# A change to a kernel

A Trainium2 kernel in raw Bass. Each change is traced through the code before it is run; then its result is given, and at the end why.

## The inputs

From the reference program:

~~~python
kernel_name = 'mk_perceiver_d2_seqx_r4_f1c90a'
~~~

The reference program's inputs, by name, type and shape:

~~~text
x: float32 [8, 64, 512]
ctx_1024: float32 [8, 1601, 256]
mask_BxS2_bf1: bool [8, 1601]
L0_xattn_Wq: float32 [512, 512]
L0_xattn_bq: float32 [512]
L0_xattn_Wk: float32 [256, 512]
L0_xattn_bk: float32 [512]
L0_xattn_Wv: float32 [256, 512]
L0_xattn_bv: float32 [512]
L0_xattn_Wkv_dca: float32 [256, 1024]
L0_xattn_bkv_dca: float32 [1024]
L0_xattn_qn_w: float32 [32]
L0_xattn_qn_b: float32 [32]
L0_xattn_kn_w: float32 [32]
L0_xattn_kn_b: float32 [32]
L0_xattn_kn_dca_w: float32 [32]
L0_xattn_kn_dca_b: float32 [32]
L0_xattn_Wo: float32 [512, 512]
L0_xattn_bo: float32 [512]
L0_attn_W_Q: float32 [16, 128, 512]
L0_attn_W_K: float32 [16, 128, 512]
L0_attn_W_V: float32 [16, 128, 512]
L0_attn_W_O: float32 [16, 512, 128]
L0_ffn_gate_w: float32 [8, 512]
L0_ffn_w_up: float32 [1408, 512]
L0_ffn_w_gate: float32 [1408, 512]
L0_ffn_w_down: float32 [512, 1408]
L0_ffn_up_A: float32 [8, 16, 512]
L0_ffn_up_B: float32 [8, 1408, 16]
L0_ffn_gate_A: float32 [8, 16, 512]
L0_ffn_gate_B: float32 [8, 1408, 16]
L0_ffn_down_A: float32 [8, 16, 1408]
L0_ffn_down_B: float32 [8, 512, 16]
L1_xattn_Wq: float32 [512, 2048]
L1_xattn_Wk: float32 [256, 1024]
L1_xattn_Wv: float32 [256, 1024]
L1_xattn_Wo: float32 [2048, 512]
L1_attn_w_qkv: float32 [2560, 512]
L1_attn_w_o: float32 [512, 2048]
L1_ffn_w_up: float32 [1024, 512]
L1_ffn_w_down: float32 [512, 1024]
~~~

## The kernel

This version passes the check below. Parts that the changes do not touch are left out, as marked.

~~~python
from contextlib import ExitStack
import numpy as np
import concourse.bass as bass
import concourse.mybir as mybir
F32 = mybir.dt.float32
F32R = mybir.dt.float32r
BF16 = mybir.dt.bfloat16
U8 = mybir.dt.uint8
U32 = mybir.dt.uint32
ALU = mybir.AluOpType
ACT = mybir.ActivationFunctionType
AX = mybir.AxisListType
P = 128
B, S, D = 8, 64, 512
T = B * S // P
DC = D // P
# ... lines 17 to 21 left out
LN_EPS = 1e-5
def spread(ap, n):
    return ap.unsqueeze(2).broadcast_to([ap.shape[0], ap.shape[1], n])
class Stage:
    held = []
    def __init__(self, nc, name):
        self.nc, self.name, self.stack = nc, name, ExitStack()
# ... lines 29 to 36 left out
    def sem(self, name):
        Stage.held.append(self.nc.alloc_semaphore(f"{self.name}_{name}"))
        return Stage.held[-1]
class Bank:
    def __init__(self, st, ps, index, uses):
        self.at, self.uses = ps[:, index, :], uses
        self.full, self.free = st.sem(f"full{index}"), st.sem(f"free{index}")
# ... lines 44 to 51 left out
class Schedule:
    def __init__(self, steps):
        self.steps, self.part, self.place, self.counts = steps, None, {}, {}
    def begin(self, part):
        self.part = part
    def add(self, name, bank):
# ... lines 58 to 61 left out
        bank, n = self.place[part, name]
# ... lines 63 to 65 left out
def split(v, hi, lo, exact):
    return v.tensor_tensor(lo, exact, hi.bitcast(F32), ALU.subtract)
# ... lines 68 to 71 left out
class Link:
    def __init__(self, st, name):
        self.sem, self.n = st.sem(name), 0
# ... lines 75 to 80 left out
def sequences(ap, t):
    return ap.rearrange("p k (s b r n) -> p k s b r n", b=2, r=2, n=S)[:, :, t // 2, :, t % 2, :]
class NormTranspose:
    def __init__(self, st, c, ps, banks=(0, 1), transposed=True, apart=False):
        self.c, self.ps, self.banks, self.transposed, self.apart = c, ps, banks, transposed, apart
        self.stats = st.sb("ln_stats", [P, T, 6])
        self.meanvar = st.sb("ln_meanvar", [P, T, 2])
        self.rstd = st.sb("ln_rstd", [P, T])
        self.stats_done = st.sem("ln_stats_done")
        self.meanvar_done = st.sem("ln_meanvar_done")
        self.rstd_done = st.sem("ln_rstd_done")
        self.xn_done = st.sem("ln_xn_done")
        self.flipped = st.sem("ln_flipped")
        self.xT_done = st.sem("ln_xT_done")
    def vector(self, v):
        c = self.c
        for t in range(T + 1):
            if t < T:
                v.bn_stats(self.stats[:, t, :], c.X[:, t, :]).then_inc(self.stats_done, 1)
            if t >= 1:
                v.wait_ge(self.stats_done, t)
                v.bn_aggr(self.meanvar[:, t - 1, :], self.stats[:, t - 1, :]).then_inc(self.meanvar_done, 1)
        for t in range(T):
            v.wait_ge(self.rstd_done, 2 * t + 2)
            v.tensor_scalar(c.xn[:, t, :], c.X[:, t, :], self.meanvar[:, t, 0:1], self.rstd[:, t:t + 1],
                            ALU.subtract, ALU.mult).then_inc(self.xn_done, 1)
    def gpsimd(self, g):
        for t in range(T):
            rstd = self.rstd[:, t:t + 1]
            g.wait_ge(self.meanvar_done, t + 1)
            g.tensor_scalar(rstd, self.meanvar[:, t, 1:2], LN_EPS, None, ALU.add).then_inc(self.rstd_done, 1)
            g.wait_ge(self.rstd_done, 2 * t + 1)
            g.tensor_tensor(rstd, rstd, self.c.minus_half[:, 0:1], ALU.pow).then_inc(self.rstd_done, 1)
    def tensor(self, pe):
        c = self.c
        for t in range(T):
            pe.wait_ge(self.xn_done, t + 1)
            if t >= 2:
                pe.wait_ge(self.xT_done, t - 1)
            for k in range(DC):
                mm = pe.transpose(self.ps[:, self.banks[t % 2], k * P:(k + 1) * P],
                                  c.xn[:, t, k * P:(k + 1) * P], c.ident[:, :])
            mm.then_inc(self.flipped, 1)
    def scalar(self, act):
        c = self.c
        for t in range(T):
            act.wait_ge(self.flipped, t + 1)
            src = self.ps[:, self.banks[t % 2], :].rearrange("p (k n) -> p k n", k=DC)
            if self.apart:
                act.activation(sequences(c.xT[:, :, :], t), src.rearrange("p k (b n) -> p k b n", b=2), ACT.Copy
# ... lines 131 to 136 stand in the diff
        with nc.Block() as block:
            @block.sync
            def _(sp):
                sp.dma_start(c.X[:, :, :], x.rearrange("b s d -> (b s) d").rearrange("(t p) d -> p t d", p=P)
                             ).then_inc(loaded, 16)
                sp.dma_start(c.ident[:, :], c.tables["identity"]).then_inc(loaded, 16)
# ... lines 143 to 155 left out
class SmallSoftmax:
    def __init__(self, st, scale, mask, groups=T, keys=P):
        self.scale, self.mask, self.groups, self.keys = scale, mask, groups, keys
        self.logits = [st.sb(f"logits{i}", [P, groups, keys]) for i in range(2)]
        self.probs = [st.sb(f"probs{i}", [P, groups, keys]) for i in range(2)]
        self.rowmax = st.sb("rowmax", [P, 2, groups])
        self.rowsum = st.sb("rowsum", [P, 2, groups])
        self.scores_ready = st.sem("scores_ready")
        self.masked = st.sem("masked")
        self.max_done = st.sem("max_done")
        self.shifted = st.sem("shifted")
        self.exp_done = st.sem("exp_done")
        self.sum_done = st.sem("sum_done")
        self.inverse_done = st.sem("inverse_done")
        self.probs_ready = st.sem("probs_ready")
        self.probs_flipped = st.sem("probs_flipped")
    def vector_before_exp(self, v, bank, par, n, released=None):
        L = self.logits[par]
# ... lines 174 to 179 left out
        v.tensor_reduce(self.rowmax[:, par, :], L[:, :, :], AX.X, ALU.max).then_inc(self.max_done, 1)
# ... lines 181 to 222 left out
        ps = st.psum()
# ... lines 224 to 242 left out
def x0_queries_and_side_keys(nc, c, d, ps, qT, wkv, bk, kn, ctxT, load_context):
    with Stage(nc, "x0a") as st:
        ln = NormTranspose(st, c, ps)
        exact = st.sb("exact", [P, CC, 2, 2, 8 * HD0])
        wq = st.sb("wq", [P, DC, D])
# ... lines 248 to 271 left out
        zeroed = st.sem("zeroed")
# ... lines 273 to 278 left out
        rstd = st.sem("rstd")
        normed = st.sem("normed")
        flipped = st.sem("flipped")
# ... lines 282 to 293 left out
        with nc.Block() as block:
            @block.sync
            def _(sp):
# ... lines 297 to 308 left out
                for j in range(4):
                    rows = slice(32 * j, 32 * j + 32)
# ... lines 311 to 317 left out
            def _(g):
                ln.gpsimd(g)
                for j in range(4):
                    rows = slice(32 * j, 32 * j + 32)
# ... lines 322 to 529 left out
def x0_main_attention(nc, c, d, ps, qT, wkv, bk, kn, ctxT, y, load_context, y_loaded, load_output):
    with Stage(nc, "x0b") as st:
# ... lines 532 to 590 left out
        zeroed, ready, prepared = st.sem("zeroed"), st.sem("ready"), st.sem("prepared")
        y_hi, y_done = st.sem("y_hi"), st.sem("y_done")
        k_done, sq_done, w_made, w_done, rstd_done = (st.sem("k_done"), st.sem("sq_done"), st.sem("w_made"),
                                                      st.sem("w_done"), st.sem("rstd_done"))
# ... lines 595 to 601 left out
        apart = st.sem("apart")
# ... lines 603 to 614 left out
        with nc.Block() as block:
# ... lines 616 to 800 left out
                steps(lambda e: deviations(0, e[1], e[2]) if e[0] == "T" else None, step)
            @block.vector
            def _(v):
# ... lines 804 to 845 left out
                def step(part, seq, n):
# ... lines 847 to 904 left out
                    if f is not None:
# ... lines 906 to 908 left out
                        for j in range(4):
                            rows = slice(32 * j, 32 * j + 32)
# ... lines 911 to 922 left out
            def _(act):
                def take(seq, e):
# ... lines 925 to 942 left out
                    if e[0] == "W":
                        _, half, j = e
                        rows = 32 * chunks[j][1]
# ... lines 946 to 970 left out
                def place_queries(seq, half):
                    for j in range(4):
                        rows = slice(32 * j, 32 * j + 32)
# ... lines 974 to 1001 left out
def x0_output(nc, c, d, ps, ctxT, wo, bo, wo_loaded):
    with Stage(nc, "x0c") as st:
        projected, biased = st.sem("projected"), st.sem("biased")
        with nc.Block() as block:
# ... lines 1006 to 1014 left out
            def _(v):
                v.wait_ge(wo_loaded, 32)
                for t in range(T):
                    v.tensor_tensor(c.X[:, t, :], c.X[:, t, :], bo[:, :], ALU.add).then_inc(biased, 1)
# ... lines 1019 to 1023 left out
def self_attention_0(nc, c, d):
    with Stage(nc, "a0") as st:
        ps = st.psum()
# ... lines 1027 to 1032 left out
        xT = split_pair("xT", [P, DC, B * S])
        zT = [split_pair(f"zT{u}", [P, 2, T // 2, P]) for u in range(2)]
        zeros = st.sb("zeros", [P, P], F32R)
        qk = [[st.sb(f"qk{u}{k}", [P, B * S]) for k in range(2)] for u in range(2)]
# ... lines 1037 to 1048 stand in the diff
        z_hi, z_done = st.sem("z_hi"), st.sem("z_done")
        projected, apart = st.sem("projected"), st.sem("apart")
# ... lines 1051 to 1053 left out
        def window(h, text):
            return [(h + {"W": 1, "N": -1, "F": -1, "V": -1, "O": -2}.get(w[0], 0), w[0], int(w[1:] or 0))
                    for w in text.split()]
        EVEN = "W0 P0 N W1 W2 P1 O F S V G"
        ODD = "W0 P0 N W1 P1 P2 P3 W2 O F S V G"
# ... lines 1059 to 1065 stand in the diff
            return window(0, EVEN) + window(1, "P0 N P1 P2 P3 O F S V G") + window(2, "N O F V") + window(3, "O")
        sched = Schedule(STEPS)
        for part in ("prologue", "body", "last"):
# ... lines 1069 to 1075 stand in the diff
                    fill += 2
        def wait_free(pe, part, i, name):
# ... lines 1078 to 1092 left out
        with nc.Block() as block:
# ... lines 1094 to 1113 left out
            def _(g):
                ln.gpsimd(g)
            @block.tensor
# ... lines 1117 to 1133 stand in the diff
                            second, second_done = wait_free(pe, part, i, (off, op, 1))
                        if op == "W" and k == 0:
                            pe.wait_ge(wn_loaded[u], 48 * nth + 48)
                        if op == "G":
                            pe.wait_ge(won_loaded[u], 16 * nth + 16)
                        if op in "WG":
                            for j in range(DC):
                                src = wn[u][k][:, j * P:(j + 1) * P] if op == "W" else won[u][:, j, :]
                                mm = pe.transpose(out[:, j * P:(j + 1) * P], src, c.ident[:, :])
                            mm.then_inc(done, 1)
                        if op == "P":
# ... lines 1145 to 1149 left out
                            else:
                                for n in range(2):
                                    rows = slice((2 * (k - 2) + n) * P, (2 * (k - 2) + n) * P + P)
# ... lines 1153 to 1173 left out
                        if op == "V":
                            wait_copied(pe, part, i, (off, "F", 0))
                            pe.wait_ge(v_done, nth + 1)
                            pe.sem_inc(apart, 1)
# ... lines 1178 to 1184 left out
                        if op == "O":
# ... lines 1186 to 1188 left out
                            for t in range(T):
                                mm = matmul3(pe, ps[:, 4 + t, :], [a[:, t % 2, t // 2, :] for a in zT[u]],
# ... lines 1191 to 1207 stand in the diff
                            sm.scalar_exp(act, u, h)
                            continue
                        src, done = wait_full(act, part, i, (off, op, k))
                        if op == "W":
                            hi = wvT[0][:, :, u, :] if k == 2 else wT[u][k][0][:, :, :]
                            act.activation(hi, src.rearrange("p (j e) -> p j e", j=DC), ACT.Copy).then_inc(wT_hi, 1)
                        if op == "G":
# ... lines 1215 to 1234 left out
            def _(v):
                for sem in free:
# ... lines 1237 to 1249 stand in the diff
                                v.wait_ge(z_hi, 2 * h + (r + 1))
                                split(v, *[a[:, r, :, :].rearrange("p s n -> p (s n)") for a in zT[u]], src[:, 0:T * S]
# ... lines 1252 to 1255 left out
                        if op in "WG":
# ... lines 1257 to 1264 left out
                            split(v, hi, lo, src).then_inc(done, 1)
                            wait_copied(v, part, i, (off, op, k))
                            v.sem_inc(wT_done if op == "W" else wo_done, 1)
# ... lines 1268 to 1281 left out
        ps = st.psum()
# ... lines 1283 to 1289 left out
def ffn_routing(nc, c, d, ps, cb, mk, a0, ad, bdT):
    with Stage(nc, "fr") as st:
        ln = NormTranspose(st, c, ps)
# ... lines 1293 to 1424 left out
def ffn_hidden(nc, c, d, ps, cb, mk, a0, ad, bdT):
    with Stage(nc, "fh") as st:
# ... lines 1427 to 1435 left out
        xT = split_pair("xT", [P, DC, B * S])
# ... lines 1437 to 1439 left out
        both = [st.sb(f"both{u}", [P, B * S]) for u in range(2)]
        mixed = split_pair("mixed", [P, HT, B * S])
        low = [st.sb(f"low{s}", [P, B * S]) for s in range(2)]
        zeros = st.sb("zeros", [P, P])
        loaded = [st.sem(f"loaded{u}") for u in range(2)]
        loaded_d = [st.sem(f"loaded_d{u}") for u in range(2)]
        x_hi, x_done = st.sem("x_hi"), st.sem("x_done")
        w_hi, w_done = st.sem("w_hi"), st.sem("w_done")
# ... lines 1448 to 1454 left out
        zeroed = st.sem("zeroed")
        apart = st.sem("apart")
# ... lines 1457 to 1459 left out
        U, G, LOW = ps[:, 2, :], ps[:, 3, :], (ps[:, 4, :], ps[:, 5, :])
        def window(off, text):
            return [(off + {"W": 1, "w": 1, "L": 1, "l": 1, "A": -1}.get(w[0], 0), w[0], int(w[1:] or 0))
                    for w in text.split()]
# ... lines 1464 to 1473 left out
        for part in ("prologue", "body", "last"):
# ... lines 1475 to 1498 left out
        with nc.Block() as block:
            @block.sync
            def _(sp):
                def load(u, m):
                    rows = bass.ds(m * P, P)
# ... lines 1504 to 1621 left out
            def _(v):
# ... lines 1623 to 1631 left out
                def body(part, i, first):
                    for off, op, k in plan(part):
                        u, h = (off + 1) % 2, first + off
                        if op in "wld":
# ... lines 1636 to 1647 left out
                            v.sem_inc(wd_done if op == "d" else w_done, 1)
                        if op == "G":
                            v.wait_ge(silu_done, 2 * h + k + 3)
                            v.wait_ge(g_ready, 2 * h + k + 1)
                            v.tensor_tensor(prod[k], silu[k], G, ALU.mult).then_inc(prod_done, 1)
                            v.wait_ge(prod_done, 2 * h + k + 3)
                            v.tensor_tensor(ch[u][k], prod[k], cb[k][:, :], ALU.mult).then_inc(ch_done, 1)
                            if k == 1:
                                v.wait_ge(ch_done, 2 * h + 2)
                                if part != "prologue":
                                    v.wait_ge(mixed_done, h)
                                    v.sem_inc(apart, 1)
# ... lines 1660 to 1665 left out
                ins.then_inc(zeroed, 1)
                v.wait_ge(zeroed, 2)
                v.tensor_tensor(low[0][:, :], low[0][:, :], low[1][:, :], ALU.add).then_inc(low_done, 1)
# ... lines 1669 to 1671 left out
H1, HD1, KV1 = 16, 128, 8
# ... lines 1673 to 1676 left out
def cross_attention_1(nc, c, d):
    with Stage(nc, "x1") as st:
        ps = st.psum()
# ... lines 1680 to 1691 left out
                sp.dma_start(y[0:TAIL1, FULL, :], row[FULL * P:KEYS]).then_inc(y_loaded[j], 16)
        x1_queries(nc, c, d, ps, qz, wkT, mask8, load_context, mask_loaded)
# ... lines 1694 to 1718 stand in the diff
                for b in range(B):
                    keys = d["mask_BxS2_bf1"][b:b + 1, :]
                    sp.dma_start(mask8[KT * b:KT * b + FULL, :], keys[:, 0:FULL * P].rearrange("a (t p) -> (a t) p", p=P)
                                 ).then_inc(mask_loaded, 16)
                    sp.dma_start(mask8[KT * b + FULL:KT * b + KT, 0:TAIL1], keys[:, FULL * P:KEYS]).then_inc(mask_loaded, 16)
# ... lines 1724 to 1732 stand in the diff
                    for m in range(2):
                        for k in range(CC):
# ... lines 1735 to 1745 stand in the diff
                    mm.then_inc(q_banks[h % 2].full, 1)
            @block.scalar
# ... lines 1748 to 1779 stand in the diff
    with Stage(nc, "x1b") as st:
        LIFE, LAG_SUB, LAG_HI, LAG_LO, LAG_PV = 17, 14, 15, 16, 17
        SLOTS = LIFE + 1
        COLS = H1 * S // 2
        yv = [st.sb(f"yv{i}", [P, KT, DKV], F32R) for i in range(2)]
        yT = [st.sb(f"yT{i}", [P, CC, KEYS], F32R) for i in range(2)]
        qy = [st.sb(f"qy{i}", [P, CC, H1 * S], F32R) for i in range(2)]
# ... lines 1787 to 1789 left out
        py = st.sb("py", [P, CC, COLS])
# ... lines 1791 to 1831 left out
        apart = st.sem("apart")
# ... lines 1833 to 2114 left out
def x1_output(nc, c, d, ps, zT):
    with Stage(nc, "x1c") as st:
        G = 2
        split_pair = lambda name, shape: [st.sb(f"{name}{i}", shape, F32R) for i in ("hi", "lo")]
        wo = [st.sb(f"wo{i}", [P, G, D]) for i in range(H1 // G)]
        w2 = [split_pair(f"w{u}", [P, G, D]) for u in range(2)]
        z2 = [split_pair(f"z{u}", [P, G, B * S]) for u in range(2)]
        loaded, projected = [st.sem(f"loaded{i}") for i in range(H1 // G)], st.sem("projected")
        w_hi, z_hi, w_done, z_done = st.sem("w_hi"), st.sem("z_hi"), st.sem("w_done"), st.sem("z_done")
        used = st.sem("used")
        with nc.Block() as block:
# ... lines 2126 to 2145 left out
            def _(act):
                for i in range(H1 // G):
                    if i >= 2:
                        act.wait_ge(used, i - 1)
                    act.activation(z2[i % 2][0][:, :, :], zT[:, G * i:G * i + G, :], ACT.Copy).then_inc(z_hi, 1)
                    act.wait_ge(loaded[i], 16)
                    act.activation(w2[i % 2][0][:, :, :], wo[i][:, :, :], ACT.Copy).then_inc(w_hi, 1)
            @block.vector
            def _(v):
                for i in range(H1 // G):
                    v.wait_ge(z_hi, i + 1)
                    split(v, z2[i % 2][0][:, :, :], z2[i % 2][1][:, :, :], zT[:, G * i:G * i + G, :]).then_inc(z_done, 1)
                    v.wait_ge(w_hi, i + 1)
                    split(v, w2[i % 2][0][:, :, :], w2[i % 2][1][:, :, :], wo[i][:, :, :]).then_inc(w_done, 1)
# ... lines 2160 to 2162 left out
HR, KVR, HDR = 32, 4, 64
PAIRSR = HR // KVR // 2
def self_attention_1(nc, c, d, load_after, gpsimd_after, scalar_after):
    with Stage(nc, "a1") as st:
        ps = st.psum()
# ... lines 2168 to 2175 left out
        xT = split_pair("xT", [P, DC, B * S])
        zT = [split_pair(f"zT{u}", [P, 2, T // 2, P]) for u in range(2)]
        zeros = st.sb("zeros", [P, P], F32R)
# ... lines 2179 to 2183 left out
        qT = [st.sb(f"qT{i}", [P, B * S]) for i in range(2)]
        kT = st.sb("kT", [P, B * S])
# ... lines 2186 to 2197 stand in the diff
        z_hi, z_done = st.sem("z_hi"), st.sem("z_done")
        v_done = st.sem("v_done")
# ... lines 2200 to 2202 left out
        apart = st.sem("apart")
# ... lines 2204 to 2206 left out
        def window(off, text):
            return [(off + {"W": 1, "Q": 1, "A": 1, "F": -1, "V": -1, "O": -2}.get(w[0], 0), w[0], int(w[1:] or 0))
                    for w in text.split()]
        HEAD = "W R0 F0 F1 O G S Q N V C"
        INNER = "W R0 F0 F1 O G S Q N V"
        TAIL = "W R0 A0 F0 F1 O G A1 S"
        PAIRS = KVR * PAIRSR
# ... lines 2214 to 2226 stand in the diff
            fill = 0
            for entry in plan(part):
                for name in fills(*entry):
                    sched.add(name, fill % 4)
                    fill += 1
                if part == "body" and entry in ((2, "B", 0), (1, "Q", 0), (3, "Q", 0)):
# ... lines 2233 to 2253 left out
        with nc.Block() as block:
            @block.sync
            def _(sp):
# ... lines 2257 to 2266 left out
                def reload(u, m):
                    sp.wait_ge(wT_done, m - 1)
                    sp.sem_inc(apart, 1)
                    load_query(u, m)
                    sp.wait_ge(wo_done, m - 1)
                    sp.sem_inc(apart, 1)
# ... lines 2273 to 2275 left out
                for dst, src in ((turn, c.tables["turn"]), (cosine, c.tables["cosine"]), (sine, c.tables["sine"])):
                    sp.dma_start(dst[:, :], src).then_inc(tables_loaded, 16)
                for b in range(2):
                    sp.dma_start(causal[S * b:S * b + S, :], c.tables["causal"][S * b:S * b + S, S * b:S * b + S]
                                 ).then_inc(tables_loaded, 16)
# ... lines 2281 to 2283 left out
                with sp.Fori(0, KVR - 1) as g:
                    sp.wait_ge(kv_done, 2 * g + 2)
                    sp.sem_inc(apart, 1)
# ... lines 2287 to 2293 left out
            def _(g_):
                ln.gpsimd(g_)
                g_.wait_ge(tables_loaded, 80)
                def body(part, i, first):
                    for off, op, k in plan(part):
# ... lines 2299 to 2305 left out
                        g_.sem_inc(apart, 1)
                        g_.tensor_tensor(straight[k][:, :], src[:, :], cosine[:, :], ALU.mult).then_inc(straight_done, 1)
                steps(g_, body)
                gpsimd_after(g_)
            @block.tensor
# ... lines 2311 to 2324 stand in the diff
                        nth = (PAIRSR // 2 * i if part != "prologue" else -2) + (1 + off // 2)
# ... lines 2326 to 2331 stand in the diff
                            for j in range(DC):
                                mm = pe.transpose(out[:, j * P:(j + 1) * P], wn[u][:, j * P:(j + 1) * P], c.ident[:, :])
                            mm.then_inc(done, 1)
                        if op == "G":
                            pe.wait_ge(won_loaded[u], 16 * nth + 16)
                            pe.sem_inc(apart, 1)
                            for j in range(DC):
                                mm = pe.transpose(out[:, j * P:(j + 1) * P], won[u][:, j, :], c.ident[:, :])
                            mm.then_inc(done, 1)
                        if op == "A":
                            if k == 0:
                                pe.wait_ge(kv_loaded, 32 * g + 32)
                            pe.sem_inc(apart, 1)
                            for j in range(DC):
                                mm = pe.transpose(out[:, j * HDR:(j + 1) * HDR], wkvn[k][:, j * P:(j + 1) * P],
                                                  c.ident[0:HDR, 0:HDR])
# ... lines 2348 to 2353 stand in the diff
                                pe.wait_ge(wT_done, m + 1)
                                w = [a[:, :].rearrange("p (j e) -> p j e", j=DC) for a in wT[u]]
                            for j in range(DC):
                                mm = matmul3(pe, out, [a[:, j, :] for a in w], [a[:, j, :] for a in xT],
# ... lines 2358 to 2363 stand in the diff
                                for j in range(DC):
                                    mm = pe.matmul(out[:, n * HDR:(n + 1) * HDR], c.xT[:, j, n * P:(n + 1) * P],
# ... lines 2366 to 2370 left out
                        if op == "S":
# ... lines 2372 to 2374 left out
                            for t in range(T):
                                for half in range(2):
                                    rows = slice(HDR * half, HDR * half + HDR)
# ... lines 2378 to 2383 left out
                        if op == "F":
                            pe.wait_ge(sm.probs_ready, 2 * m + k + 1)
                            pe.sem_inc(apart, 1)
# ... lines 2387 to 2390 left out
                        if op == "V":
# ... lines 2392 to 2396 left out
                            pe.sem_inc(apart, 1)
# ... lines 2398 to 2406 left out
                        if op == "O":
# ... lines 2408 to 2410 left out
                            for t in range(T):
                                mm = matmul3(pe, ps[:, 4 + t, :], [a[:, t % 2, t // 2, :] for a in zT[u]],
# ... lines 2413 to 2430 stand in the diff
                                sm.scalar_exp(act, half, 2 * m + half)
                            continue
                        if op == "V":
# ... lines 2434 to 2464 left out
            def _(v):
                for sem in (*free, rotated):
# ... lines 2467 to 2479 stand in the diff
                                v.wait_ge(z_hi, 2 * m + (r + 1))
                                split(v, *[a[:, r, :, :].rearrange("p s n -> p (s n)") for a in zT[u]], src[:, 0:T * S]
# ... lines 2482 to 2485 left out
                        if op in "WG":
# ... lines 2487 to 2489 left out
                            split(v, hi[:, :], lo[:, :], src).then_inc(done, 1)
                            wait_copied(v, part, i, (off, op, k))
                            v.sem_inc(lo_done, 1)
                        if op == "A":
                            if k == 0:
# ... lines 2495 to 2498 left out
                                split(v, wkT[0][:, :, 1, :], wkT[1][:, :, 1, :], both).then_inc(done, 1)
                            wait_copied(v, part, i, (off, op, k))
                            v.sem_inc(kv_done, 1)
                        if op == "R":
# ... lines 2503 to 2505 left out
                            v.tensor_tensor(crossed[:, :], src, sine[:, :], ALU.mult).then_inc(done, 1)
# ... lines 2507 to 2556 left out
def ternary_ffn(nc, c, d, wn, signed, wsum, loaded, signs_done, sums_done, low):
    with Stage(nc, "tf") as st:
        ps = st.psum()
        wq = [st.sb(f"wq{k}", [P, 4096], BF16) for k in range(2)]
# ... lines 2561 to 2565 left out
        xT = [st.sb(f"xT{i}", [P, DC, B * S], F32R) for i in ("hi", "lo")]
# ... lines 2567 to 2572 left out
        ln = NormTranspose(st, c, ps)
# ... lines 2574 to 2576 left out
        x_hi, x_done = st.sem("x_hi"), st.sem("x_done")
# ... lines 2578 to 2582 left out
        W, Y = ps[:, 2:4, :], ps[:, 6:8, :]
        both = lambda ap: ap.rearrange("p a n -> p (a n)")
# ... lines 2585 to 2588 left out
        with nc.Block() as block:
            @block.gpsimd
            def _(g):
                ln.gpsimd(g)
                for t in range(T):
                    rows = slice(t * P, (t + 1) * P)
# ... lines 2595 to 2675 left out
            def _(act):
# ... lines 2677 to 2683 left out
                def high(n):
                    t, down = items[n]
                    if down:
                        for o in range(2):
                            act.wait_ge(h_flipped, 2 * t + o + 1)
                            if t >= 1:
                                act.wait_ge(walsh_full, items.index((t - 1, 1)) + 1)
                            act.activation(both(hT[0][:, 4 * o:4 * o + 4, :]), ps[:, o, :], ACT.Copy).then_inc(h_hi, 1)
# ... lines 2692 to 2806 left out
    def __init__(self, sb, tables):
        self.X = sb("X", [P, T, D])
        self.xn = sb("xn", [P, T, D])
        self.xT = sb("xT", [P, DC, B * S])
        self.ident = sb("ident", [P, P])
        self.minus_half = sb("minus_half", [P, 16])
        self.tables = tables
# ... lines 2814 to 2843 left out
~~~

## The check

Each version is built for the chip and then run in the instruction-level simulator with its race detector on. The run must end, and the outputs must be finite and agree with the reference within bounds. A version can fail by a data race, a semaphore race, a deadlock, NaN or inf, wrong values, a read of memory that it has not written, or a refusal by the build. The simulator fills memory that was never written with NaN and refuses most reads of bytes that still belong to an earlier tile.

## Change 1, to the kernel above

~~~diff
--- before.py
+++ after.py
@@ -131,6 +131,53 @@
                                ).then_inc(self.xT_done, 1)
             else:
                 act.activation(c.xT[:, :, t * P:(t + 1) * P], src, ACT.Copy).then_inc(self.xT_done, 1)
+class NormSplit(NormTranspose):
+    def __init__(self, st, c, ps, banks, xT, apart=False):
+        super().__init__(st, c, ps, banks, apart=apart)
+        self.xT, self.x_hi, self.x_done = xT, st.sem("ln_x_hi"), st.sem("ln_x_done")
+    def turned(self, t):
+        src = self.ps[:, self.banks[t], :]
+        return src.rearrange("p (k b n) -> p k b n", k=DC, b=2) if self.apart else src.rearrange("p (k n) -> p k n", k=DC)
+    def tile(self, ap, t):
+        return sequences(ap[:, :, :], t) if self.apart else ap[:, :, t * P:(t + 1) * P]
+    def vector(self, v):
+        c = self.c
+        for t in range(T + 1):
+            if t < T:
+                v.bn_stats(self.stats[:, t, :], c.X[:, t, :]).then_inc(self.stats_done, 1)
+            if t >= 1:
+                v.wait_ge(self.stats_done, t)
+                v.bn_aggr(self.meanvar[:, t - 1, :], self.stats[:, t - 1, :]).then_inc(self.meanvar_done, 1)
+        for t in range(T):
+            v.wait_ge(self.rstd_done, t // 2 * 2 + 2)
+            v.tensor_scalar(c.xn[:, t, :], c.X[:, t, :], self.meanvar[:, t, 0:1], self.rstd[:, t:t + 1],
+                            ALU.subtract, ALU.mult).then_inc(self.xn_done, 1)
+    def gpsimd(self, g):
+        for h in range(T // 2):
+            rstd = self.rstd[:, 2 * h:2 * h + 2]
+            g.wait_ge(self.meanvar_done, 2 * h + 2)
+            g.tensor_scalar(rstd, self.meanvar[:, 2 * h:2 * h + 2, 1], LN_EPS, None, ALU.add).then_inc(self.rstd_done, 1)
+            g.wait_ge(self.rstd_done, 2 * h + 1)
+            g.tensor_tensor(rstd, rstd, self.c.minus_half[:, 0:2], ALU.pow).then_inc(self.rstd_done, 1)
+    def tensor(self, pe):
+        c = self.c
+        for t in range(T):
+            pe.wait_ge(self.xn_done, t + 1)
+            for k in range(DC):
+                mm = pe.transpose(self.ps[:, self.banks[t], k * P:(k + 1) * P], c.xn[:, t, k * P:(k + 1) * P], c.ident[:, :])
+            mm.then_inc(self.flipped, 1)
+    def scalar(self, act):
+        for t in range(T):
+            act.wait_ge(self.flipped, t + 1)
+            act.activation(self.tile(self.xT[0], t), self.turned(t), ACT.Copy).then_inc(self.x_hi, 1)
+    def scalar_exact(self, act):
+        for t in range(T):
+            act.wait_ge(self.flipped, t + 1)
+            act.activation(self.tile(self.c.xT, t), self.turned(t), ACT.Copy).then_inc(self.xT_done, 1)
+    def vector_low(self, v):
+        for t in range(T):
+            v.wait_ge(self.x_hi, t + 1)
+            split(v, self.tile(self.xT[0], t), self.tile(self.xT[1], t), self.turned(t)).then_inc(self.x_done, 1)
 def load_x(nc, c, x):
     with Stage(nc, "load") as st:
         loaded = st.sem("loaded")
@@ -1037,12 +1084,11 @@
         vn = st.sb("vn", [P, T, 2, P])
         pT = [st.sb(f"pT{u}", [P, T * S]) for u in range(2)]
         causal = st.sb("causal", [P, S])
-        ln = NormTranspose(st, c, ps, apart=True)
+        ln = NormSplit(st, c, ps, (4, 5, 6, 7), xT, apart=True)
         sm = SmallSoftmax(st, HDA ** -0.5, causal[:, :].unsqueeze(1).broadcast_to([P, T, S]), keys=S)
         wn_loaded = [st.sem(f"wn_loaded{u}") for u in range(2)]
         won_loaded = [st.sem(f"won_loaded{u}") for u in range(2)]
         mask_loaded, zeroed = st.sem("mask_loaded"), st.sem("zeroed")
-        x_hi, x_done = st.sem("x_hi"), st.sem("x_done")
         wT_hi, wT_done = st.sem("wT_hi"), st.sem("wT_done")
         wo_hi, wo_done = st.sem("wo_hi"), st.sem("wo_done")
         v_done = st.sem("v_done")
@@ -1059,7 +1105,7 @@
         STEPS = HA // 2 - 2
         def plan(part):
             if part == "prologue":
-                return ([(0, "W", k) for k in range(3)] + window(0, "W0 P0 W1 W2 P1 G S")
+                return ([(0, "W", 0), (0, "L", 0), (0, "W", 1), (0, "W", 2)] + window(0, "W0 P0 W1 W2 P1 G S")
                         + window(1, "W0 P0 N W1 P1 P2 P3 W2 F S V G"))
             if part == "body":
                 return window(0, EVEN) + window(1, ODD)
@@ -1069,7 +1115,7 @@
             sched.begin(part)
             fill = 0
             for h, op, k in plan(part):
-                for n in range({"N": 0, "O": 0, "V": 2}.get(op, 1)):
+                for n in range({"L": 0, "N": 0, "O": 0, "V": 2}.get(op, 1)):
                     sched.add((h, op, k + n), fill % 4)
                     fill += 1
                 if part == "body" and (op, k) == ("P", 3):
@@ -1117,17 +1163,13 @@
             def _(pe):
                 pe.sem_inc(sm.probs_flipped, 2)
                 pe.sem_inc(sm.masked, 2)
-                ln.tensor(pe)
-                pe.wait_ge(ln.xT_done, T)
-                pe.wait_ge(x_done, T)
-                pe.wait_ge(zeroed, 1)
-                for t in range(T):
-                    pe.matmul(ps[:, 4 + t, :], zeros[:, :], xT[0][:, 0, :], start=True, stop=False,
-                              skip_group_check=True)
                 def body(part, i, first):
                     for off, op, k in plan(part):
                         u, h = off % 2, first + off
                         nth = (i if part != "prologue" else -1) + (1 + off // 2)
+                        if op == "L":
+                            ln.tensor(pe)
+                            pe.wait_ge(ln.x_done, T)
                         if op in "WGPSFV":
                             out, done = wait_free(pe, part, i, (off, op, k))
                         if op == "V":
@@ -1191,17 +1233,19 @@
                                              [a[:, :] for a in woT[u]], start=False, stop=final, skip_group_check=True)
                                 if final:
                                     mm.then_inc(projected, 1)
+                    if part == "prologue":
+                        pe.wait_ge(zeroed, 1)
+                        for t in range(T):
+                            pe.matmul(ps[:, 4 + t, :], zeros[:, :], xT[0][:, 0, :], start=True, stop=False,
+                                      skip_group_check=True)
                 steps(pe, body)
             @block.scalar
             def _(act):
-                ln.scalar(act)
-                for t in range(T):
-                    act.wait_ge(ln.xT_done, t + 1)
-                    act.activation(sequences(xT[0][:, :, :], t), sequences(c.xT[:, :, :], t), ACT.Copy
-                                   ).then_inc(x_hi, 1)
                 def body(part, i, first):
                     for off, op, k in plan(part):
                         u, h = off % 2, first + off
+                        if op == "L":
+                            ln.scalar(act)
                         if op not in "WGPFVS":
                             continue
                         if op == "S":
@@ -1237,13 +1281,12 @@
                     v.sem_inc(sem, 1)
                 v.memset(zeros[:, :].bitcast(F32), 0.0).then_inc(zeroed, 1)
                 ln.vector(v)
-                for t in range(T):
-                    v.wait_ge(x_hi, t + 1)
-                    split(v, *[sequences(a[:, :, :], t) for a in (*xT, c.xT)]).then_inc(x_done, 1)
                 v.wait_ge(mask_loaded, 32)
                 def body(part, i, first):
                     for off, op, k in plan(part):
                         u, h = off % 2, first + off
+                        if op == "L":
+                            ln.vector_low(v)
                         if op == "V":
                             for r in range(2):
                                 src, done = wait_full(v, part, i, (off, op, r))
@@ -1694,25 +1737,27 @@
         x1_attention(nc, c, d, ps, qz, wkT, y, mask8, load_context, y_loaded, mask_loaded)
         x1_output(nc, c, d, ps, qz)
 def x1_queries(nc, c, d, ps, qz, wkT, mask8, load_context, mask_loaded):
+    PARTS = H1 // 2
     with Stage(nc, "x1a") as st:
-        ln = NormTranspose(st, c, ps)
         wq = st.sb("wq", [P, DC, H1 * HD1])
         w2 = [st.sb(f"wq{i}", [P, DC, H1 * HD1], F32R) for i in ("hi", "lo")]
         xT = [st.sb(f"xT{i}", [P, DC, B * S], F32R) for i in ("hi", "lo")]
+        ln = NormSplit(st, c, ps, (0, 1, 6, 7), xT)
         wk = st.sb("wk", [P, CC, KV1 * HD1])
-        w_hi, w_done, x_hi, x_done = st.sem("w_hi"), st.sem("w_done"), st.sem("x_hi"), st.sem("x_done")
-        wq_loaded, wk_loaded = [st.sem(f"wq_loaded{i}") for i in range(4)], st.sem("wk_loaded")
+        w_hi, w_done, first_done = st.sem("w_hi"), st.sem("w_done"), st.sem("first_done")
+        wq_loaded, wk_loaded = [st.sem(f"wq_loaded{i}") for i in range(PARTS)], st.sem("wk_loaded")
         mask_cleared = st.sem("mask_cleared")
-        part = lambda i: slice(i * H1 * HD1 // 4, (i + 1) * H1 * HD1 // 4)
+        part = lambda i: slice(i * H1 * HD1 // PARTS, (i + 1) * H1 * HD1 // PARTS)
         flips = [Bank(st, ps, 2 + i, 0) for i in range(2)]
         q_banks = [Bank(st, ps, 4 + i, 0) for i in range(2)]
         with nc.Block() as block:
             @block.sync
             def _(sp):
-                sp.dma_start(wk[:, :, :], d["L1_xattn_Wk"].rearrange("(c p) n -> p c n", p=P)).then_inc(wk_loaded, 16)
-                for i in range(4):
+                for i in range(PARTS):
                     sp.dma_start(wq[:, :, part(i)], d["L1_xattn_Wq"][:, part(i)].rearrange("(c p) n -> p c n", p=P)
                                  ).then_inc(wq_loaded[i], 16)
+                    if i == 0:
+                        sp.dma_start(wk[:, :, :], d["L1_xattn_Wk"].rearrange("(c p) n -> p c n", p=P)).then_inc(wk_loaded, 16)
                 for j in range(len(QUADS1)):
                     load_context(sp, d["ctx_1024"][0], j)
                 sp.wait_ge(mask_cleared, 1)
@@ -1724,9 +1769,12 @@
             @block.gpsimd
             def _(g):
                 ln.gpsimd(g)
+                g.wait_ge(w_hi, 1)
+                split(g, w2[0][:, :, part(0)], w2[1][:, :, part(0)], wq[:, :, part(0)]).then_inc(first_done, 1)
                 g.memset(mask8[:, :], 0).then_inc(mask_cleared, 1)
             @block.tensor
             def _(pe):
+                ln.tensor(pe)
                 pe.wait_ge(wk_loaded, 16)
                 for f in range(KV1 // 2):
                     out = flips[f % 2].wait_free(pe, 0, f // 2)
@@ -1735,11 +1783,13 @@
                             mm = pe.transpose(out[:, (2 * m + k) * P:(2 * m + k + 1) * P],
                                               wk[:, k, (2 * f + m) * P:(2 * f + m + 1) * P], c.ident[:, :])
                     mm.then_inc(flips[f % 2].full, 1)
-                ln.tensor(pe)
-                pe.wait_ge(x_done, T)
+                pe.wait_ge(ln.x_done, T)
                 for h in range(H1):
                     out = q_banks[h % 2].wait_free(pe, 0, h // 2)
-                    pe.wait_ge(w_done, h // (H1 // 4) + 1)
+                    if h < 2:
+                        pe.wait_ge(first_done, 1)
+                    else:
+                        pe.wait_ge(w_done, h // 2)
                     for j in range(DC):
                         mm = matmul3(pe, out, [a[:, j, h * P:(h + 1) * P] for a in w2], [a[:, j, :] for a in xT],
                                      start=(j == 0), stop=(j == DC - 1))
@@ -1748,32 +1798,26 @@
             def _(act):
                 for bank in (*flips, *q_banks):
                     act.sem_inc(bank.free, 1)
+                def high(i):
+                    act.wait_ge(wq_loaded[i], 16)
+                    act.activation(w2[0][:, :, part(i)], wq[:, :, part(i)], ACT.Copy).then_inc(w_hi, 1)
+                high(0)
+                ln.scalar(act)
+                high(1)
                 for f in range(KV1 // 2):
                     src = flips[f % 2].wait_full(act, 0, f // 2)
                     act.activation(wkT[:, 2 * f:2 * f + 2, :].rearrange("p m n -> p (m n)"), src, ACT.Copy
                                    ).then_inc(flips[f % 2].free, 1)
-                ln.scalar(act)
-                for t in range(T):
-                    act.wait_ge(ln.xT_done, t + 1)
-                    act.activation(xT[0][:, :, t * P:(t + 1) * P], c.xT[:, :, t * P:(t + 1) * P], ACT.Copy
-                                   ).then_inc(x_hi, 1)
-                def high(i):
-                    act.wait_ge(wq_loaded[i], 16)
-                    act.activation(w2[0][:, :, part(i)], wq[:, :, part(i)], ACT.Copy).then_inc(w_hi, 1)
-                high(0)
                 for h in range(H1):
-                    if h % 4 == 1 and h < H1 - 4:
-                        high(h // 4 + 1)
+                    if h % 2 == 0 and h < H1 - 4:
+                        high(h // 2 + 2)
                     src = q_banks[h % 2].wait_full(act, 0, h // 2)
                     act.activation(qz[:, h, :], src, ACT.Copy).then_inc(q_banks[h % 2].free, 1)
             @block.vector
             def _(v):
                 ln.vector(v)
-                for t in range(T):
-                    rows = slice(t * P, (t + 1) * P)
-                    v.wait_ge(x_hi, t + 1)
-                    split(v, xT[0][:, :, rows], xT[1][:, :, rows], c.xT[:, :, rows]).then_inc(x_done, 1)
-                for i in range(4):
+                ln.vector_low(v)
+                for i in range(1, PARTS):
                     v.wait_ge(w_hi, i + 1)
                     split(v, w2[0][:, :, part(i)], w2[1][:, :, part(i)], wq[:, :, part(i)]).then_inc(w_done, 1)
 def x1_attention(nc, c, d, ps, qz, wkT, y, mask8, load_context, y_loaded, mask_loaded):
@@ -2186,12 +2230,11 @@
         vn = st.sb("vn", [P, T * HDR])
         pT = [st.sb(f"pT{u}", [P, T * S]) for u in range(2)]
         causal = st.sb("causal", [P, S])
-        ln = NormTranspose(st, c, ps, apart=True)
+        ln = NormSplit(st, c, ps, (4, 5, 6, 7), xT, apart=True)
         sm = SmallSoftmax(st, HDR ** -0.5, causal[:, :].unsqueeze(1).broadcast_to([P, T, S]), keys=S)
         wn_loaded = [st.sem(f"wn_loaded{u}") for u in range(2)]
         won_loaded = [st.sem(f"won_loaded{u}") for u in range(2)]
         kv_loaded, tables_loaded, zeroed = st.sem("kv_loaded"), st.sem("tables_loaded"), st.sem("zeroed")
-        x_hi, x_done = st.sem("x_hi"), st.sem("x_done")
         wT_hi, wT_done = st.sem("wT_hi"), st.sem("wT_done")
         wo_hi, wo_done = st.sem("wo_hi"), st.sem("wo_done")
         kv_hi, kv_done = st.sem("kv_hi"), st.sem("kv_done")
@@ -2214,13 +2257,13 @@
         STEPS = KVR - 1
         def plan(part):
             if part == "prologue":
-                return (window(1, "A0 A1 W") + window(2, "B") + window(1, "Q") + window(2, "R1 W R0 G S C Q N")
+                return (window(1, "A0 L A1 W X") + window(2, "B") + window(1, "Q") + window(2, "R1 W R0 G S C Q N")
                         + window(3, "W R0 F0 F1 G S Q N V"))
             if part == "body":
                 return (window(0, INNER) + window(1, TAIL) + window(2, "B") + window(1, "Q N") + window(2, "R1")
                         + window(1, "V") + window(2, HEAD) + window(3, INNER))
             return window(0, INNER) + window(1, "R0 F0 F1 O G S N V") + window(2, "F0 F1 O V") + window(3, "O")
-        fills = lambda off, op, k: [] if op in "NO" else [(off, op, 0), (off, op, 1)] if op in "SV" else [(off, op, k)]
+        fills = lambda off, op, k: [] if op in "LXNO" else [(off, op, 0), (off, op, 1)] if op in "SV" else [(off, op, k)]
         sched = Schedule(STEPS)
         for part in ("prologue", "body", "last"):
             sched.begin(part)
@@ -2311,14 +2354,6 @@
             def _(pe):
                 pe.sem_inc(sm.probs_flipped, 2)
                 pe.sem_inc(sm.masked, 2)
-                ln.tensor(pe)
-                pe.wait_ge(ln.xT_done, T)
-                pe.wait_ge(x_done, T)
-                pe.wait_ge(zeroed, 1)
-                pe.wait_ge(tables_loaded, 80)
-                for t in range(T):
-                    pe.matmul(ps[:, 4 + t, :], zeros[:, :], xT[0][:, 0, :], start=True, stop=False,
-                              skip_group_check=True)
                 def body(part, i, first):
                     for off, op, k in plan(part):
                         u, m, g = off % 2, first + off, head_no(part, i, off)
@@ -2326,6 +2361,9 @@
                         outs = [wait_free(pe, part, i, name) for name in fills(off, op, k)]
                         if outs:
                             out, done = outs[0]
+                        if op == "L":
+                            ln.tensor(pe)
+                            pe.wait_ge(tables_loaded, 80)
                         if op == "W":
                             pe.wait_ge(wn_loaded[u], 16 * nth + 16)
                             pe.sem_inc(apart, 1)
@@ -2348,6 +2386,8 @@
                             mm.then_inc(done, 1)
                         if op in "BQ":
                             if op == "B":
+                                if part == "prologue":
+                                    pe.wait_ge(ln.x_done, T)
                                 pe.wait_ge(kv_done, 2 * g + 1)
                                 w = [a[:, :, :, :].rearrange("p j t n -> p j (t n)") for a in wkT]
                             else:
@@ -2358,6 +2398,8 @@
                                              start=(j == 0), stop=(j == DC - 1))
                             mm.then_inc(done, 1)
                         if op == "C":
+                            if part == "prologue":
+                                pe.wait_ge(ln.xT_done, T)
                             pe.wait_ge(kv_done, 2 * g + 2)
                             pe.sem_inc(apart, 1)
                             for n in range(T):
@@ -2413,18 +2455,22 @@
                                              [a[:, :] for a in woT[u]], start=False, stop=final, skip_group_check=True)
                                 if final:
                                     mm.then_inc(projected, 1)
+                    if part == "prologue":
+                        pe.wait_ge(zeroed, 1)
+                        for t in range(T):
+                            pe.matmul(ps[:, 4 + t, :], zeros[:, :], xT[0][:, 0, :], start=True, stop=False,
+                                      skip_group_check=True)
                 steps(pe, body)
             @block.scalar
             def _(act):
-                ln.scalar(act)
-                for t in range(T):
-                    act.wait_ge(ln.xT_done, t + 1)
-                    act.activation(sequences(xT[0][:, :, :], t), sequences(c.xT[:, :, :], t), ACT.Copy
-                                   ).then_inc(x_hi, 1)
                 def body(part, i, first):
                     for off, op, k in plan(part):
                         u, m, g = off % 2, first + off, head_no(part, i, off)
-                        if op in "NOR":
+                        if op == "L":
+                            ln.scalar(act)
+                        if op == "X":
+                            ln.scalar_exact(act)
+                        if op in "LXNOR":
                             continue
                         if op == "S":
                             for half in range(2):
@@ -2467,13 +2513,12 @@
                     v.sem_inc(sem, 1)
                 v.memset(zeros[:, :].bitcast(F32), 0.0).then_inc(zeroed, 1)
                 ln.vector(v)
-                for t in range(T):
-                    v.wait_ge(x_hi, t + 1)
-                    split(v, *[sequences(a[:, :, :], t) for a in (*xT, c.xT)]).then_inc(x_done, 1)
-                v.wait_ge(tables_loaded, 80)
                 def body(part, i, first):
                     for off, op, k in plan(part):
                         u, m, g = off % 2, first + off, head_no(part, i, off)
+                        if op == "L":
+                            ln.vector_low(v)
+                            v.wait_ge(tables_loaded, 80)
                         if op == "V":
                             for r in range(2):
                                 src, done = wait_full(v, part, i, (off, op, r))
~~~

### Trace

1. Hunks in order.
- New class `NormSplit`: `stats`, `meanvar`, `rstd`, new semaphores `ln_x_hi`, `ln_x_done`, four PSUM banks, writes to `xT[0]`/`xT[1]`, optional `c.xT`.
- a0 setup: `ln` on banks 4 to 7, old `x_hi`, `x_done` removed.
- a0 plan: pseudo-op "L" after the first W, no fill for it.
- a0 engines: norm work moves to "L"; the zero matmuls on banks 4 to 7 move to the end of the prologue.
- x1a: banks (0, 1, 6, 7), eight `wq` parts, `first_done`, part 0 split on gpsimd, reordered DMAs and ACT work.
- a1 setup and plan: "L" and "X", `fills` skips both, banks 4 to 7.
- a1 engines: waits for `x_done`, `xT_done`, `tables_loaded`, `zeroed` move.

2. Statistics, T = 8*64/128 = 4. gpsimd h=0 waits `meanvar_done` 2, adds epsilon on columns 0:2 (`rstd_done` 1), waits 1, pow (2). h=1 waits `meanvar_done` 4, reaches 3, waits 3, reaches 4. VectorE waits `t // 2 * 2 + 2` = 2, 2, 4, 4. Each scale is final before its read. `meanvar[:, 2h:2h+2, 1]` is [P, 2] with step 2, `rstd` is [P, 2], and `minus_half` is [P, 16] read at 0:2. All operands are in SBUF, which GpSimd may use. The separate Q7 cores do not matter here, and the wait on `rstd_done` orders add and pow anyway.

3. Shape and legality of the split. `turned(t)` is one bank, 512 fp32, seen as p k b n = 4, 2, 64. `sequences(xT, t)` is p k b n with the same 4, 2, 64. `tensor_tensor(lo, exact, hi)` has one PSUM input and one SBUF input; the Trainium skill's PSUM page allows at most one PSUM tensor. Both sides have three free dims, as the removed `sequences` splits had. The output is 4 bytes wide.

4. Are the bank accesses ordered? PE writes bank t and increments `flipped`; ACT waits `flipped` t+1, reads, increments `x_hi`; VectorE waits `x_hi` t+1 and reads. Between ACT's first read and VectorE's read the order is strict per bank. PE reuses no bank inside the norm because the four banks are distinct, so dropping the `t >= 2` wait is safe.

5. a0 prologue by hand. PE: W0 into slot bank 0, then "L": waits `xn_done` 1..4, transposes into 4..7, waits `x_done` 4. VectorE: `free` increments, memset, `ln.vector`, W0 split, `vector_low`. ACT: W0 high, `ln.scalar`. Is there a cycle? VectorE's `ln.vector` needs only gpsimd; its W0 split needs PE W0 and ACT W0, both ahead of their "L"; `vector_low` needs ACT "L", which needs PE transposes, which need `xn_done`. No backward edge. "L" on ACT then meets `if op not in "WGPFVS": continue`.

6. a0 zero matmuls. They write banks 4 to 7 with start=True after `x_done` 4, which follows both readers. The prologue has no "O", so no accumulation precedes them; ordinary fills use `fill % 4`, banks 0 to 3. The first "O" comes in the body, after them on PE. `zeroed` is still awaited, and `xT[0]` is complete. Closed.

7. Does a0 still read `c.xT`, which nothing writes there now? The value projection operand lines are left out. The printed part makes `wvT[0]` a high half, which fits a split product with `xT`; no printed a0 line reads `c.xT`. The verdict does not rest on the unseen line.

8. x1a parts. `PARTS` = 8, part i is 256 columns, heads 2i and 2i+1. ACT: `high(0)`, `high(1)`, then h = 0, 2, ..., 10 gives `high(2)`...`high(7)`, since h < 12. All eight are done, `w_hi` ends at 8. VectorE i=1..7 waits `w_hi` 2..8 and raises `w_done` to 7. PE: h=0, 1 wait `first_done`; h=2 waits 1 (part 1); h=8 waits 4 (part 4); h=15 waits 7 (part 7). Exact match.

9. Cycle in x1a? ACT at h=10 issues `high(7)`, waiting only for a DMA. At h=0 it issues `high(2)` before draining bank 4; PE h=0 needs part 0 only. gpsimd waits `w_hi` 1, raised by ACT's first work. `mask_cleared` comes after that split; sp waits for it only after its issued loads. PE does `ln.tensor`, then the `wk` flips, whose ACT copies follow `ln.scalar` and `high(1)`. `high(1)` waits only for its DMA. No cycle.

10. gpsimd split in x1a: reads `wq` part 0 and `w2[0]` part 0, writes `w2[1]` part 0, all SBUF. The `wq` bytes are ordered through ACT's `wq_loaded[0]` wait and then `w_hi`. VectorE starts at part 1, so no overlapping writes. Is every semaphore single-producer? `w_hi` ACT, `w_done` VectorE, `first_done` gpsimd. Yes. Banks: norm 0, 1, 6, 7; flips 2, 3; queries 4, 5. Disjoint.

11. Space: tiles are unchanged in x1a apart from allocation order; semaphores grow by 4 for the parts plus `first_done`, offset by nothing, so about 5. The total cannot be formed.

12. a1 prologue: A0, L, A1, W, X, B, Q. PE: A0, transposes into 4..7, `tables_loaded` 80, A1, W, then B waits `x_done` 4. Q follows B. C waits `xT_done` 4 and is the reader of `c.xT`. ACT: A0, `ln.scalar`, A1, W, `scalar_exact`, B. VectorE: `ln.vector`, A0, `vector_low`, tables, A1, W. A0 on VectorE needs ACT A0 and PE A0 only. `scalar_exact` waits `flipped`, already 4. No cycle.

13. a1 zero matmuls at the end of the prologue write 4 to 7. VectorE readers are closed by `x_done` at B, ACT's second readers by `xT_done` at C, both earlier in PE's prologue. `zeroed` is awaited. Every prologue fill goes to 0..3.

14. Can ACT's `scalar_exact` read bank 4+t while VectorE's `vector_low` reads the same bank? No printed semaphore orders these two. The PSUM page of the Trainium skill counts read against read as a collision if simultaneous. Timing: with the page figures, ACT hi copies take about (172+512)/1.2 = 570 ns, VectorE splits about (120+512)/0.96 = 660 ns. If VectorE is ready, its t=0..3 reads end near 1230, 1890, 2550, 3210 ns, ACT's hi at 2280. ACT then does A1 (about 360) and W (about 570), reaching bank 4 near 3210 and bank 7 near 4900. VectorE left bank 4 two microseconds earlier. VectorE's A0 work could delay it somewhat, but ACT follows the same bank order, behind by A1 and W. Overlap is unlikely, and two reads change no bytes. It remains an open, small risk.

15. `tables_loaded` in a1: does any earlier op use the tables? PE before it runs A0 (`kv_loaded`) and transposes with `c.ident`; VectorE before it runs A0 and `vector_low`. Rotation "R" comes later on both. gpsimd has its own wait. The gpsimd and VectorE filters for unknown ops are partly left out; printed tests (`op in "WG"`, "A", "R", "V") do not match "L" or "X".

16. Weighing: counts, banks and write-before-read orders close. The riskiest new access is ACT's second read of banks 4 to 7 in `scalar_exact`; against PE's overwrite it is closed by `pe.wait_ge(ln.xT_done, T)` at "C", and against VectorE only by timing. The expectation is a pass, with a bank conflict as the main alternative.

Verdict before the run: it passes the check (chance of passing: 77 in 100).

### Result

The version failed with a data race.

~~~text
PsumBankConflict: PSUM bank conflict (core 0): Activation READ(a1_ps) and the earlier DVE READ(a1_ps) both use PSUM bank 4, partitions 0-31, and nothing orders them: the earlier instruction is DVE instruction #2259 and engine Activation is only synchronized with DVE instructions through #2256.
Prior Instruction I-24901 : DVE TensorTensor wait:S[a1_ln_x_hi]>=1 out=[dt.float32r@a1_xTlo_set:[[2048, 128], [512, 4], [128, 2], [1, 64]]] in=[dt.float32@a1_ps_set+2048:[[4096, 128], [1, 512]], dt.float32@a1_xThi_set:[[2048, 128], [512, 4], [128, 2], [1, 64]]] op=AluOpType.subtract  update:S[a1_ln_x_done]++1
Current Instruction I-24562 : ACT Activation wait:S[a1_ln_flipped]>=1 out=[dt.float32@xT_set:[[2048, 128], [512, 4], [128, 2], [1, 64]]] in=[dt.float32@a1_ps_set+2048:[[4096, 128], [1, 512]], 0, 1, 0] func=ActivationFunctionType.Copy  update:S[a1_ln_xT_done]++1
~~~

## Trying a fix

Step 14 found it: `scalar_exact` waits only for `flipped` >= 1, while DVE #2259, the `vector_low` split, reads the same bank 4; Activation knows DVE through #2256. The second reader must wait for `x_done`, per tile, inside `scalar_exact`. Only a1 calls it.

~~~diff
--- before.py
+++ after.py
@@ -173,5 +173,5 @@
     def scalar_exact(self, act):
         for t in range(T):
-            act.wait_ge(self.flipped, t + 1)
+            act.wait_ge(self.x_done, t + 1)
             act.activation(self.tile(self.c.xT, t), self.turned(t), ACT.Copy).then_inc(self.xT_done, 1)
     def vector_low(self, v):
~~~

Each count of `x_done` follows the split of the same bank, and that split follows `x_hi` and `flipped`, so nothing is lost by the replaced wait. No cycle appears: `vector_low` needs only ACT's "A0" and "L", both ahead of "X". No semaphore or tile is added. PE's zero matmuls stay behind `x_done` and `xT_done`. The remaining risk is a fault later in a1 that this message hid, possibly in left-out lines. Chance of passing: 88 in 100.

The patched version passed the check.

The pass confirms that the wait on `x_done` closes the reported conflict, and it shows no second fault behind it. The patch cures the fault and keeps the whole change. It gives up only the freedom for the exact copy of a tile to run before or beside that tile's split. The replaced wait loses nothing, since `scalar` had already waited for all of `flipped`. The patched version was not run on a chip.

## Why change 1 failed

Two engines that access one PSUM bank in the same quadrant must be ordered, reads against reads included; the rule comes from the message and from the Trainium skill's PSUM page. Before the change ScalarE alone read the transposed banks, and VectorE split from `c.xT` in SBUF. On a chip, the skill reports, simultaneous reads raise `PSUM_COLLISION` and mostly return wrong data. Whether these two would overlap was left to timing.

The trace in hindsight. Step 14 found the exact pair and wrote "No printed semaphore orders these two", then set it aside as a small risk on estimated times. The checker asks for an order, not for an overlap, so that sentence should have decided the verdict.

The same step said "two reads change no bytes". That is no defence: the PSUM page it cited says colliding readers mostly get wrong data. Step 16 weighed the pair as closed against VectorE "only by timing", which is not a closure.

Step 4 covers only ScalarE's first read, which `x_hi` orders. Steps 12 and 13 checked deadlock and the PE overwrite; `pe.wait_ge(ln.xT_done, T)` orders PE after ScalarE, never ScalarE after VectorE. Step 12's order of operations also shows that a wait on `x_done` at "X" is free of a cycle, and the patched version bears that out.

To carry over. When a change makes two engines access the same PSUM bank in the same quadrant, find for every pair of accesses, two reads included, an order from one to the other; a wait of each reader on the bank's writer alone does not order the two readers, and estimated timing does not replace that order.
